# Set-up stage: a short chain of scratch instructions over PSUM banks 0 to 3, xnT2 and ident, on the Vector, Scalar, Tensor and Sync queues

A Trainium2 kernel in raw Bass, reviewed for correctness before it was run.

## The reference

~~~python
import numpy as np
import jax
import jax.numpy as jnp
def _softmax(x, axis=-1):
    return jax.nn.softmax(x, axis=axis)
def _gelu(x):
    return jax.nn.gelu(x, approximate=True)
def _silu(x):
    return jax.nn.silu(x)
def _sigmoid(x):
    return jax.nn.sigmoid(x)
def _layernorm(x, axis=-1, eps=1e-05):
    m = jnp.mean(x, axis=axis, keepdims=True)
    v = jnp.var(x, axis=axis, keepdims=True)
    return (x - m) / jnp.sqrt(v + eps)
def _scatter_add(tgt, idx, src, axis=0):
    return tgt.at[idx].add(src)
def _segment_sum(src, seg, n):
    return jax.ops.segment_sum(src, seg, n)
kernel_name = 'mk_hybrid_d1_jaxref_r4_43a52b'
def setup_inputs(seed: int=0):
    np.random.seed(seed)
    _w = jnp.asarray
    def _L0_attn_a_setup():
        import jax, jax.numpy as jnp
        import numpy as np
        B, S, H_HID, H = (4, 1024, 256, 16)
        D = H_HID // H
        def _gated_deltanet(x, Wq, bq, Wk, bk, Wv, bv, Wbeta, bbeta, Wo, bo):
            batch, seq, _ = x.shape
            q = (x @ Wq + bq).reshape(batch, seq, H, D)
            k = (x @ Wk + bk).reshape(batch, seq, H, D)
            v = (x @ Wv + bv).reshape(batch, seq, H, D)
            k = k / (jnp.linalg.norm(k, axis=-1, keepdims=True) + 1e-06)
            beta = jax.nn.sigmoid(x @ Wbeta + bbeta)[..., None]
            q = jnp.transpose(q, (1, 0, 2, 3))
            k = jnp.transpose(k, (1, 0, 2, 3))
            v = jnp.transpose(v, (1, 0, 2, 3))
            beta = jnp.transpose(beta, (1, 0, 2, 3))
            def _step(Sm, inputs):
                q_t, k_t, v_t, beta_t = inputs
                Sk = jnp.einsum('bhde,bhe->bhd', Sm, k_t)
                delta = v_t - Sk
                Sm = Sm + beta_t[..., None] * jnp.einsum('bhd,bhe->bhde', delta, k_t)
                o_t = jnp.einsum('bhde,bhe->bhd', Sm, q_t)
                return (Sm, o_t)
            S0 = jnp.zeros((batch, H, D, D), dtype=x.dtype)
            _, outputs = jax.lax.scan(_step, S0, (q, k, v, beta))
            outputs = jnp.transpose(outputs, (1, 0, 2, 3)).reshape(batch, seq, H_HID)
            return outputs @ Wo + bo
        key = jax.random.key(seed)
        ks = jax.random.split(key, 12)
        sc = 1.0 / np.sqrt(H_HID)
        return {'x': jax.random.normal(ks[0], (B, S, H_HID), jnp.float32), 'Wq': jax.random.normal(ks[1], (H_HID, H_HID), jnp.float32) * sc, 'bq': jnp.zeros((H_HID,), jnp.float32), 'Wk': jax.random.normal(ks[2], (H_HID, H_HID), jnp.float32) * sc, 'bk': jnp.zeros((H_HID,), jnp.float32), 'Wv': jax.random.normal(ks[3], (H_HID, H_HID), jnp.float32) * sc, 'bv': jnp.zeros((H_HID,), jnp.float32), 'Wbeta': jax.random.normal(ks[4], (H_HID, H), jnp.float32) * sc, 'bbeta': jnp.zeros((H,), jnp.float32), 'Wo': jax.random.normal(ks[5], (H_HID, H_HID), jnp.float32) * sc, 'bo': jnp.zeros((H_HID,), jnp.float32)}
    _L0_attn_a_in = _L0_attn_a_setup()
    def _L0_attn_b_setup():
        import math
        import jax, jax.numpy as jnp
        import numpy as np
        D_MODEL = 256
        N_HEADS = 16
        HEAD_DIM = D_MODEL // N_HEADS
        ROPE_BASE = 10000.0
        EPS = 1e-06
        def rmsnorm(x, w, eps=EPS):
            xf = x.astype(jnp.float32)
            rms = jax.lax.rsqrt(jnp.mean(xf * xf, axis=-1, keepdims=True) + eps)
            return (xf * rms).astype(x.dtype) * w
        def apply_rope(x, cos, sin):
            d2 = x.shape[-1] // 2
            x1, x2 = (x[..., :d2], x[..., d2:])
            c = cos[None, None, :, :]
            s = sin[None, None, :, :]
            return jnp.concatenate([x1 * c - x2 * s, x2 * c + x1 * s], axis=-1)
        key = jax.random.key(seed)
        ks = jax.random.split(key, 7)
        B, T = (2, 512)
        x = jax.random.normal(ks[0], (B, T, D_MODEL), dtype=jnp.float32)
        scale = 1.0 / math.sqrt(D_MODEL)
        Wq = jax.random.normal(ks[1], (D_MODEL, D_MODEL), dtype=jnp.float32) * scale
        Wk = jax.random.normal(ks[2], (D_MODEL, D_MODEL), dtype=jnp.float32) * scale
        Wv = jax.random.normal(ks[3], (D_MODEL, D_MODEL), dtype=jnp.float32) * scale
        Wo = jax.random.normal(ks[4], (D_MODEL, D_MODEL), dtype=jnp.float32) * scale
        q_norm_w = jnp.ones((HEAD_DIM,), dtype=jnp.float32)
        k_norm_w = jnp.ones((HEAD_DIM,), dtype=jnp.float32)
        return {'x': x, 'Wq': Wq, 'Wk': Wk, 'Wv': Wv, 'Wo': Wo, 'q_norm_w': q_norm_w, 'k_norm_w': k_norm_w}
    _L0_attn_b_in = _L0_attn_b_setup()
    def _L0_ffn_setup():
        import jax, jax.numpy as jnp
        import numpy as np
        from jax import lax
        DIM = 256
        INTER = 128
        N_EXPERTS = 16
        TOPK = 4
        ROUTE_SCALE = 2.5
        VOCAB = 8000
        def _silu_and_mul(gu):
            gate, up = jnp.split(gu, 2, axis=-1)
            return jax.nn.silu(gate) * up
        key = jax.random.key(seed)
        ks = jax.random.split(key, 8)
        x = jax.random.normal(ks[0], (2, 128, DIM), dtype=jnp.float32)
        input_ids = jax.random.randint(ks[1], (2, 128), 0, VOCAB)
        s = 0.02
        gate_w = jax.random.normal(ks[2], (N_EXPERTS, DIM), dtype=jnp.float32) * s
        gate_b = jax.random.normal(ks[3], (N_EXPERTS,), dtype=jnp.float32) * s
        w13 = jax.random.normal(ks[4], (N_EXPERTS, 2 * INTER, DIM), dtype=jnp.float32) * s
        w2 = jax.random.normal(ks[5], (N_EXPERTS, DIM, INTER), dtype=jnp.float32) * s
        w13_s = jax.random.normal(ks[6], (2 * INTER, DIM), dtype=jnp.float32) * s
        w2_s = jax.random.normal(ks[7], (DIM, INTER), dtype=jnp.float32) * s
        return {'x': x, 'input_ids': input_ids, 'gate_w': gate_w, 'gate_b': gate_b, 'w13': w13, 'w2': w2, 'w13_s': w13_s, 'w2_s': w2_s}
    _L0_ffn_in = _L0_ffn_setup()
    _d = {'L0_attn_a_x': _L0_attn_a_in['x'], 'L0_attn_a_Wq': _L0_attn_a_in['Wq'], 'L0_attn_a_bq': _L0_attn_a_in['bq'], 'L0_attn_a_Wk': _L0_attn_a_in['Wk'], 'L0_attn_a_bk': _L0_attn_a_in['bk'], 'L0_attn_a_Wv': _L0_attn_a_in['Wv'], 'L0_attn_a_bv': _L0_attn_a_in['bv'], 'L0_attn_a_Wbeta': _L0_attn_a_in['Wbeta'], 'L0_attn_a_bbeta': _L0_attn_a_in['bbeta'], 'L0_attn_a_Wo': _L0_attn_a_in['Wo'], 'L0_attn_a_bo': _L0_attn_a_in['bo'], 'L0_attn_b_Wq': _L0_attn_b_in['Wq'], 'L0_attn_b_Wk': _L0_attn_b_in['Wk'], 'L0_attn_b_Wv': _L0_attn_b_in['Wv'], 'L0_attn_b_Wo': _L0_attn_b_in['Wo'], 'L0_attn_b_q_norm_w': _L0_attn_b_in['q_norm_w'], 'L0_attn_b_k_norm_w': _L0_attn_b_in['k_norm_w'], 'L0_ffn_input_ids': _L0_ffn_in['input_ids'], 'L0_ffn_gate_w': _L0_ffn_in['gate_w'], 'L0_ffn_gate_b': _L0_ffn_in['gate_b'], 'L0_ffn_w13': _L0_ffn_in['w13'], 'L0_ffn_w2': _L0_ffn_in['w2'], 'L0_ffn_w13_s': _L0_ffn_in['w13_s'], 'L0_ffn_w2_s': _L0_ffn_in['w2_s']}
    _x0 = _d['L0_attn_a_x']
    _d['L0_attn_a_x'] = jax.random.normal(jax.random.fold_in(jax.random.key(seed), 1), (16, 512, 256), dtype=_x0.dtype)
    del _x0
    return _d
def reference(L0_attn_a_x, L0_attn_a_Wq, L0_attn_a_bq, L0_attn_a_Wk, L0_attn_a_bk, L0_attn_a_Wv, L0_attn_a_bv, L0_attn_a_Wbeta, L0_attn_a_bbeta, L0_attn_a_Wo, L0_attn_a_bo, L0_attn_b_Wq, L0_attn_b_Wk, L0_attn_b_Wv, L0_attn_b_Wo, L0_attn_b_q_norm_w, L0_attn_b_k_norm_w, L0_ffn_input_ids, L0_ffn_gate_w, L0_ffn_gate_b, L0_ffn_w13, L0_ffn_w2, L0_ffn_w13_s, L0_ffn_w2_s):
    def _L0_attn_a_ref(x, Wq, bq, Wk, bk, Wv, bv, Wbeta, bbeta, Wo, bo):
        import jax, jax.numpy as jnp
        import numpy as np
        B, S, H_HID, H = (4, 1024, 256, 16)
        D = H_HID // H
        def _gated_deltanet(x, Wq, bq, Wk, bk, Wv, bv, Wbeta, bbeta, Wo, bo):
            batch, seq, _ = x.shape
            q = (x @ Wq + bq).reshape(batch, seq, H, D)
            k = (x @ Wk + bk).reshape(batch, seq, H, D)
            v = (x @ Wv + bv).reshape(batch, seq, H, D)
            k = k / (jnp.linalg.norm(k, axis=-1, keepdims=True) + 1e-06)
            beta = jax.nn.sigmoid(x @ Wbeta + bbeta)[..., None]
            q = jnp.transpose(q, (1, 0, 2, 3))
            k = jnp.transpose(k, (1, 0, 2, 3))
            v = jnp.transpose(v, (1, 0, 2, 3))
            beta = jnp.transpose(beta, (1, 0, 2, 3))
            def _step(Sm, inputs):
                q_t, k_t, v_t, beta_t = inputs
                Sk = jnp.einsum('bhde,bhe->bhd', Sm, k_t)
                delta = v_t - Sk
                Sm = Sm + beta_t[..., None] * jnp.einsum('bhd,bhe->bhde', delta, k_t)
                o_t = jnp.einsum('bhde,bhe->bhd', Sm, q_t)
                return (Sm, o_t)
            S0 = jnp.zeros((batch, H, D, D), dtype=x.dtype)
            _, outputs = jax.lax.scan(_step, S0, (q, k, v, beta))
            outputs = jnp.transpose(outputs, (1, 0, 2, 3)).reshape(batch, seq, H_HID)
            return outputs @ Wo + bo
        return _gated_deltanet(x, Wq, bq, Wk, bk, Wv, bv, Wbeta, bbeta, Wo, bo)
    def _L0_attn_b_ref(x, Wq, Wk, Wv, Wo, q_norm_w, k_norm_w):
        import math
        import jax, jax.numpy as jnp
        import numpy as np
        D_MODEL = 256
        N_HEADS = 16
        HEAD_DIM = D_MODEL // N_HEADS
        ROPE_BASE = 10000.0
        EPS = 1e-06
        def rmsnorm(x, w, eps=EPS):
            xf = x.astype(jnp.float32)
            rms = jax.lax.rsqrt(jnp.mean(xf * xf, axis=-1, keepdims=True) + eps)
            return (xf * rms).astype(x.dtype) * w
        def apply_rope(x, cos, sin):
            d2 = x.shape[-1] // 2
            x1, x2 = (x[..., :d2], x[..., d2:])
            c = cos[None, None, :, :]
            s = sin[None, None, :, :]
            return jnp.concatenate([x1 * c - x2 * s, x2 * c + x1 * s], axis=-1)
        B, T, d = x.shape
        H, hd = (N_HEADS, HEAD_DIM)
        q = (x @ Wq).reshape(B, T, H, hd).transpose(0, 2, 1, 3)
        k = (x @ Wk).reshape(B, T, H, hd).transpose(0, 2, 1, 3)
        v = (x @ Wv).reshape(B, T, H, hd).transpose(0, 2, 1, 3)
        q = rmsnorm(q, q_norm_w)
        k = rmsnorm(k, k_norm_w)
        inv_freq = 1.0 / ROPE_BASE ** (jnp.arange(0, hd, 2, dtype=jnp.float32) / hd)
        t = jnp.arange(T, dtype=jnp.float32)
        freqs = jnp.outer(t, inv_freq)
        cos, sin = (jnp.cos(freqs), jnp.sin(freqs))
        q = apply_rope(q, cos, sin)
        k = apply_rope(k, cos, sin)
        scale = 1.0 / math.sqrt(hd)
        attn = jnp.einsum('bhqd,bhkd->bhqk', q, k) * scale
        causal = jnp.triu(jnp.full((T, T), -jnp.inf, dtype=attn.dtype), k=1)
        attn = attn + causal[None, None, :, :]
        attn = jax.nn.softmax(attn, axis=-1)
        out = jnp.einsum('bhqk,bhkd->bhqd', attn, v)
        out = out.transpose(0, 2, 1, 3).reshape(B, T, d)
        return out @ Wo
    def _L0_ffn_ref(x, input_ids, gate_w, gate_b, w13, w2, w13_s, w2_s):
        import jax, jax.numpy as jnp
        import numpy as np
        from jax import lax
        DIM = 256
        INTER = 128
        N_EXPERTS = 16
        TOPK = 4
        ROUTE_SCALE = 2.5
        VOCAB = 8000
        def _silu_and_mul(gu):
            gate, up = jnp.split(gu, 2, axis=-1)
            return jax.nn.silu(gate) * up
        B, S, D = x.shape
        xt = x.reshape(-1, D)
        T = xt.shape[0]
        scores = jax.nn.sigmoid(xt.astype(jnp.float32) @ gate_w.T)
        biased = scores + gate_b
        _, idx = lax.top_k(biased, TOPK)
        w = jnp.take_along_axis(scores, idx, axis=-1)
        w = w / jnp.sum(w, axis=-1, keepdims=True)
        w = w * ROUTE_SCALE
        comb = jnp.zeros((T, N_EXPERTS), jnp.float32)
        comb = comb.at[jnp.arange(T)[:, None], idx].add(w)
        comb = comb.astype(x.dtype)
        def expert_body(y, args):
            w13_e, w2_e, c_e = args
            h = _silu_and_mul(xt @ w13_e.T)
            return (y + c_e[:, None] * (h @ w2_e.T), None)
        y, _ = lax.scan(expert_body, jnp.zeros_like(xt), (w13, w2, comb.T))
        y = y + _silu_and_mul(xt @ w13_s.T) @ w2_s.T
        return y.astype(x.dtype).reshape(B, S, D)
    x = L0_attn_a_x
    x = x + _L0_attn_a_ref(_layernorm(x, axis=-1), L0_attn_a_Wq, L0_attn_a_bq, L0_attn_a_Wk, L0_attn_a_bk, L0_attn_a_Wv, L0_attn_a_bv, L0_attn_a_Wbeta, L0_attn_a_bbeta, L0_attn_a_Wo, L0_attn_a_bo)
    x = x + _L0_ffn_ref(_layernorm(x, axis=-1), L0_ffn_input_ids, L0_ffn_gate_w, L0_ffn_gate_b, L0_ffn_w13, L0_ffn_w2, L0_ffn_w13_s, L0_ffn_w2_s)
    x = x + _L0_attn_b_ref(_layernorm(x, axis=-1), L0_attn_b_Wq, L0_attn_b_Wk, L0_attn_b_Wv, L0_attn_b_Wo, L0_attn_b_q_norm_w, L0_attn_b_k_norm_w)
    x = x + _L0_ffn_ref(_layernorm(x, axis=-1), L0_ffn_input_ids, L0_ffn_gate_w, L0_ffn_gate_b, L0_ffn_w13, L0_ffn_w2, L0_ffn_w13_s, L0_ffn_w2_s)
    return x
_drawn_inputs = setup_inputs
def setup_inputs(seed=0):
    import zlib
    import numpy as np
    out = dict(_drawn_inputs(seed))
    spreads = {'L0_attn_a_bq': (0.0, 0.1),
     'L0_attn_a_bk': (0.0, 0.1),
     'L0_attn_a_bv': (0.0, 0.1),
     'L0_attn_a_bbeta': (0.0, 0.1),
     'L0_attn_a_bo': (0.0, 0.1),
     'L0_attn_b_q_norm_w': (1.0, 0.6),
     'L0_attn_b_k_norm_w': (1.0, 0.6)}
    factors = {'L0_ffn_gate_w': 6.441,
     'L0_ffn_gate_b': 8.0,
     'L0_ffn_w13': 5.396,
     'L0_ffn_w2': 5.378,
     'L0_ffn_w13_s': 6.718,
     'L0_ffn_w2_s': 6.711}
    for name, (base, spread) in spreads.items():
        noise = np.random.default_rng([zlib.crc32(name.encode()), seed]).standard_normal(out[name].shape)
        drawn = base * np.exp(spread * noise) if base else spread * noise
        out[name] = jnp.asarray(drawn.astype(out[name].dtype))
    for name, factor in factors.items():
        out[name] = (out[name] * factor).astype(out[name].dtype)
    return out
~~~

## The kernel before

This version passed the check below.

Parts that the change does not touch are left out, as marked.

~~~python
import math
from collections import Counter
import numpy as np
import concourse.bass as bass
from concourse import mybir
from concourse.alu_op_type import AluOpType as ALU
FP = mybir.dt.float32
BF = mybir.dt.bfloat16
U32, I32 = mybir.dt.uint32, mybir.dt.int32
ACT = mybir.ActivationFunctionType
AX = mybir.AxisListType
NB, SEQ, D, H, HD = 16, 512, 256, 16, 16
NQ = SEQ // 128
NE, INTER = 16, 128
NX = NE + 1
GROUPS = [2, 4, 4, 4, 2]
NG = len(GROUPS)
BATCH0 = [sum(GROUPS[:g]) for g in range(NG + 1)]
GROUP_OF = [g for g, n in enumerate(GROUPS) for _ in range(n)]
ROWS0 = [4 * b for b in BATCH0]
TILES_OF = [n * SEQ * 4 // 128 + NE for n in GROUPS]
TILE0 = [sum(TILES_OF[:g]) for g in range(NG + 1)]
TILES = max(TILES_OF)
# ... lines 24 to 26 left out
BIG = 3.0e38
LIGHT = 0.35
FFN_RATE, PROJECT_RATE, LAST_RATE = 0.40, 0.15, 0.4
PHASE_RATE = {LIGHT: 0.32, 1: 0.32, 2: 0.2, 3: 0.04, 4: 0.3}
# ... lines 31 to 77 left out
def stages():
# ... lines 79 to 484 left out
    def second_tiles():
        for g in range(NG):
# ... lines 487 to 489 left out
            for i in range(n + 9):
                I = TILE0[g] + i
# ... lines 492 to 597 left out
    for b in range(NB):
        main = Strand(attention(b, norms[b]))
        n = 0
        while not main.done:
            phase = main.step()
            turns += 1
            if not grown:
                last.run(LAST_RATE)
                if last.done:
                    grown = True
                    for i in range(4):
                        misc.give(i, "fy", 32)
# ... lines 610 to 626 left out
class Sems(dict):
# ... lines 628 to 630 left out
    def __missing__(self, name):
        self[name] = self.nc.alloc_semaphore("s_" + name)
        return self[name]
def bc(ap, axis, n):
    u = ap.unsqueeze(axis)
    shape = list(u.shape)
    shape[axis] = n
    return u.broadcast_to(shape)
def build(nc, T, out):
    def sb(name, shape, dt=FP):
        return nc.alloc_sbuf_tensor(name, shape, dt)
    def whole(t):
        return t[tuple(slice(None) for _ in t.shape)]
    psum = nc.alloc_psum_tensor("psum", [128, 8, 512], FP)
    x2_dram = nc.dram_tensor("x2_scratch", [NB * SEQ, D], FP, kind="Internal").ap()
    xbuck = [nc.dram_tensor(f"xbuck{i}", [TILES * 128, D], FP, kind="Internal").ap() for i in range(2)]
    ybuck = [nc.dram_tensor(f"ybuck{i}", [TILES * 128, D], FP, kind="Internal").ap() for i in range(2)]
    rows = T["x"].rearrange("(b q p) d -> p b q d", q=NQ, p=128)
    out_rows = out.rearrange("(b q p) d -> p b q d", q=NQ, p=128)
    x2_rows = x2_dram.rearrange("(b q p) d -> p b q d", q=NQ, p=128)
    ident = sb("w_ident", [128, 128])
    identb = sb("identb", [128, 128], BF)
    shared = sb("w_attn", [128, 3120])
    gw, gb = sb("w_gw", [128, 2, NE]), sb("w_gb", [128, NE])
    self32, sel = sb("w_sel", [48, NE]), sb("selb", [48, NE], BF)
    maskb = sb("maskbb", [128, 128], BF)
    region = sb("region", [128, 26624])
    xn = [sb(f"xn{i}", [128, D]) for i in range(2)]
    xnT = [sb(f"xnT{i}", [128, 2, 512]) for i in range(2)]
    xnT2 = sb("xnT2", [128, 2, 512])
    small = [sb(f"small{i}", [128, 4, 16]) for i in range(3)]
    rout = sb("rout0", [128, 4, 136])
    cpart = sb("cpart0", [128, 4, 48], BF)
    combT = [sb(f"combT{i}", [48, 512], BF) for i in range(2)]
    sil = [sb(f"sil{i}", [128, 256]) for i in range(3)]
    hid = [sb(f"hid{i}", [128, 256]) for i in range(3)]
    otc = [sb(f"otc{i}", [128, 2, 128]) for i in range(2)]
    x1 = [sb(f"x1_{i}", [128, 4, D])[:, :, :] for i in range(4)]
    x1.append(xnT2[:, :, :].rearrange("p k (a d) -> p (k a) d", d=D))
    ones, halfpow = sb("ones", [1, 128]), sb("halfpow", [128, 4])
    rec = sb("rec", [128, 3, 512])
    skb, ub = sb("skb", [128, 2, 16]), sb("ub", [128, 2, 16])
    scale2 = [sb(f"scale{g}", [128, 2, 8, 16]) for g in range(2)]
    xo = [sb(f"xo{i}", [128, D])[:, :] for i in range(2)]
    w13T, w2T = sb("w_w13T", [128, NX, 2, 2 * INTER]), sb("w_w2T", [128, NX, D])
    def within(v, shape):
        names = " ".join(f"a{i}" for i in range(len(shape)))
        return v.rearrange(f"p ({names}) -> p {names}", **{f"a{i}": n for i, n in enumerate(shape)})
    def part(at, shape):
        return within(region[:, at:at + math.prod(shape)], shape)
    def partb(at, shape):
        return within(region[:, at:at + math.prod(shape) // 2].bitcast(BF), shape)
    def inshared(at, shape):
        return within(shared[:, at:at + math.prod(shape)], shape)
    wA, bA, woA, boA = inshared(0, [2, 784]), inshared(1568, [784]), inshared(2352, [2, D]), inshared(2864, [D])
    maskf = part(0, [128])
    kq, vo = part(0, [2, 128, 32]), part(8192, [2, 128, 16])
    stage = [part(12288 + g * 6144, [3, 16, 128]) for g in range(2)]
    sq = part(24576, [16, 128])
    S, tk, tq = (rec[:, i, :].rearrange("p (g d e) -> p g d e", g=2, d=16) for i in range(3))
    block = [xnT2[:, 0, :].rearrange("p (j d) -> p j d", j=2)] + [x1[i][:, 0:2, :] for i in (1, 2, 3)]
    blockT = [xnT2[:, 1, :].rearrange("p (k t) -> p k t", k=2)] + [xnT[i][:, :, 0:256] for i in range(2)]
    xo += [part(24576 + i * 256, [D]) for i in range(4)]
    flat2 = [sc.rearrange("p a b h -> p a (b h)") for sc in scale2]
    wB, woB = inshared(0, [2, 768]), inshared(1536, [2, D])
    nw, nws = inshared(2048, [2, 16]), inshared(2080, [2, 16])
    lowerE, thr, tcol, upper32 = (inshared(2112, [NE, NE]), inshared(2368, [NE]), inshared(2384, [1]),
# ... lines 698 to 704 left out
    P = [part(10240 + i * 512, [512]) for i in range(8)]
# ... lines 706 to 740 left out
        return bank[:, 0:4 * NE].rearrange("p (j e) -> p j e", e=NE)
    def bank_of(i):
        return psum[:, i, :]
    def tiles_in(src):
        return block[src[1]] if src[0] == "block" else x1[src[1]]
    def halves(v):
        return v.rearrange("p (s h e) -> p s h e", s=2, e=16)
    def heads(v):
        return v.rearrange("p (s e) -> p s e", e=16)
    order = stages()
    s = Sems(nc)
    def scan_at(q, t):
        return 1 + 896 * q + (7 * t - 2 if t else 0)
    def scan_end(q):
        return 1 + 896 * (q + 1)
    def in_use(z):
        return ((2, 6)[z % 2], z - 1) if z < 24 else (2, z)
    def rows_before(g, slot):
        return 64 * ((ROWS0[g] + 1 - slot) // 2)
    def tensor():
        pe = Eng(nc.tensor)
        e = nc.tensor
        regs = [[e.alloc_register(f"expert{i}_{k}") for k in range(4)] for i in range(4)]
        expert = {}
        for name, *u in order:
            if name == "setup":
                pe.wait_ge(s["d_ident"], 16)
            elif name == "ln_turn":
                v, i0, i1, mi, mf = u
                pe.wait_ge(s["xn"], v)
                pe.wait_ge(s[mf[0]], mf[1])
                for i, x in enumerate((xn[i0], xn[i1])):
                    for k in range(2):
                        c = i * 256 + k * 128
                        o = e.transpose(psum[:, mi, c:c + 128], x[:, k * 128:(k + 1) * 128], ident[:, :])
                o.then_inc(s["tr"], 1)
            elif name in ("p_kq", "p_v"):
                m, xi, xt, mi, mf = u
                cols, w = (slice(0, 512), 512) if name == "p_kq" else (slice(512, 784), 272)
                j = slice((m % 2) * 128, (m % 2) * 128 + 128)
                pe.wait_ge(s["xt"], xt)
                pe.wait_ge(s["d_wA"], 32)
                pe.wait_ge(s["set"], 4)
                pe.wait_ge(s[mf[0]], mf[1])
                for k in range(2):
                    e.matmul(psum[:, mi, 0:w], blockT[xi][:, k, j], wA[:, k, cols], start=(k == 0), stop=False)
                o = e.matmul(psum[:, mi, 0:w], ones[:, :], bA[0:1, cols], start=False, stop=True)
                o.then_inc(s["pkm" if name == "p_kq" else "pvm"], 1)
            elif name == "l_turn":
                q, i, mi, mf = u
                g, slot, e0 = i // 12, i % 12 // 4, 4 * (i % 4)
                pe.wait_ge(s["bpool"], 4 * (2 * q + g) + 4)
                pe.wait_ge(s[mf[0]], mf[1])
                for j in range(4):
                    o = e.transpose(psum[:, mi, j * 128:(j + 1) * 128], stage[g][:, slot, e0 + j, :], ident[:, :])
                o.then_inc(s["ldt"], 1)
            elif name == "u_turn":
# ... lines 798 to 800 left out
                for j in range(4):
                    o = e.transpose(psum[:, mi, j * 128:(j + 1) * 128], vo[:, i // 4, :, 4 * (i % 4) + j], ident[:, :])
                o.then_inc(s["ult"], 1)
            elif name == "o_turn":
# ... lines 805 to 808 left out
                for k in range(2):
                    o = e.transpose(psum[:, mi, k * 128:(k + 1) * 128], x1[n][:, j, k * 128:(k + 1) * 128], ident[:, :])
                o.then_inc(s["ot"], 1)
            elif name == "o_proj":
# ... lines 813 to 974 left out
            elif name == "r_count":
# ... lines 976 to 981 left out
                pe.wait_ge(s[mf[0]], mf[1])
                e.matmul(psum[:, mi, 0:n], upper, flat[:, 0:n], start=True, stop=False, skip_group_check=True)
                for i in range(1, nj):
                    e.matmul(psum[:, mi, i * NE:n], onesb, flat[:, 0:n - i * NE], start=False, stop=(i == nj - 1),
                             skip_group_check=True)
                for j in range(nj):
                    o = e.matmul(psum[:, mi, n:n + NE], onesb, chosen[:, j, :], start=(j == 0), stop=(j == nj - 1),
                                 skip_group_check=True)
                o.then_inc(s["rct"], 1)
            elif name == "r_expert":
# ... lines 992 to 994 left out
                pe.wait_ge(s[mf[0]], mf[1])
                o = e.matmul(psum[0:1, mi, 0:n], ecol[0:n, :], ident[0:n, 0:n], start=True, stop=True)
                o.then_inc(s["rex"], 1)
            elif name == "t_in":
# ... lines 999 to 1006 left out
            elif name == "t_turn":
# ... lines 1008 to 1010 left out
                for k in range(2):
                    o = e.transpose(psum[:, mi, k * 128:(k + 1) * 128], xg[I % 5][:, k * 128:(k + 1) * 128], ident[:, :])
                o.then_inc(s["xT"], 1)
            elif name == "t_up":
                I, mi, mf = u
                pe.wait_ge(s["xe"], I + 1)
                pe.wait_ge(s[mf[0]], mf[1])
                for k in range(2):
                    o = e.matmul(psum[:, mi, 0:256], xgT[I % 2][:, k, :],
                                 w13T[:, bass.ds(expert[I], 1), k, :].rearrange("p a b -> p (a b)"),
                                 start=(k == 0), stop=(k == 1))
                o.then_inc(s["f1"], 1)
            elif name == "t_hturn":
                I, hi, mi, mf = u
                pe.wait_ge(s["tg"], 2 * I + 2)
                pe.wait_ge(s[mf[0]], mf[1])
                e.transpose(psum[:, mi, 0:128], hid[hi][:, 0:128], ident[:, :]).then_inc(s["th"], 1)
            elif name == "t_down":
                I, mi, mf = u
                pe.wait_ge(s["he"], I + 1)
                pe.wait_ge(s[mf[0]], mf[1])
                o = e.matmul(psum[:, mi, 0:D], hT[I % 2],
                             w2T[:, bass.ds(expert.pop(I), 1), :].rearrange("p a b -> p (a b)"), start=True, stop=True)
                o.then_inc(s["f2"], 1)
    def vector():
        dv = Eng(nc.vector)
        e = nc.vector
        def multiply_up(si, bank, lo, n):
            return e.scalar_tensor_tensor(sil[si][:, 0:n], sil[si][:, 0:n], 1.0, bank[:, lo:lo + n], ALU.add, ALU.mult)
        for name, *u in order:
            if name == "setup":
                e.memset(S[:, :, :, :], 0.0).then_inc(s["scan"], 1)
            elif name == "ln_stat":
                src, ready, p, si, sf, v = u
                xt, st = tiles_in(src), small[si]
                dv.wait_ge(s[ready[0]], ready[1])
                dv.wait_ge(s[sf[0]], sf[1])
                for i, j in enumerate((p, p + 1)):
                    e.bn_stats(st[:, j, 0:6], xt[:, j, :]).then_inc(s["st"], 1)
                    dv.wait_ge(s["st"], v - 3 + 2 * i)
                    e.bn_aggr(st[:, j, 6:8], st[:, j, 0:6]).then_inc(s["st"], 1)
            elif name == "p_sum":
                k, i = u
                n = slice(32 * i, 32 * i + 32)
                dv.wait_ge(s["bact"], 3 * k + 2)
                e.tensor_reduce(flat2[k % 2][:, 1, n], sq[:, :, n].rearrange("p e n -> p n e"), AX.X,
                                ALU.add).then_inc(s["bred"], 1)
            elif name == "p_norm":
                k, = u
                f = flat2[k % 2][:, 1, :]
                dv.wait_ge(s["bpool"], 4 * k + 1)
                e.reciprocal(f, f).then_inc(s["brec"], 1)
            elif name == "l_turn":
                q, i, mi, mf = u
                if i % 2:
                    g, slot, e0 = i // 12, i % 12 // 4, 4 * (i % 4)
                    dst = kq[:, g, :, slot * 16 + e0:slot * 16 + e0 + 4] if slot < 2 else vo[:, g, :, e0:e0 + 4]
                    dv.wait_ge(s["ldt"], 24 * q + i + 1)
                    dv.wait_ge(s["set"], 3)
                    if slot == 2:
                        dv.wait_ge(s["ult"], 8 * q)
                    e.tensor_copy(dst, psum[:, mi, :].rearrange("p (e t) -> p t e", e=4)).then_inc(s["ldd"], 1)
            elif name == "step":
                q, t, third = u
                c = scan_at(q, t)
                lag = 2 if t else 0
                ktt = bc(kq[:, :, t, 0:16], 2, 16)
                if third == 0:
                    if t == 0:
# ... lines 1080 to 1083 left out
                    if t:
                        e.tensor_tensor(tq[:, :, :, :], S[:, :, :, :], bc(kq[:, :, t - 1, 16:32], 2, 16),
                                        ALU.mult).then_inc(s["scan"], 1)
                    dv.wait_ge(s["scan"], c + 1)
# ... lines 1088 to 1093 left out
                elif third == 1:
                    dv.wait_ge(s["scan"], c + 3 + lag)
                    e.tensor_tensor(tk[:, :, :, :], bc(ub[:, :, :], 3, 16), ktt, ALU.mult).then_inc(s["scan"], 1)
                else:
                    dv.wait_ge(s["scan"], c + 4 + lag)
                    e.tensor_tensor(S[:, :, :, :], S[:, :, :, :], tk[:, :, :, :], ALU.add).then_inc(s["scan"], 1)
            elif name == "step_out":
                q, = u
                dv.wait_ge(s["scan"], scan_end(q) - 2)
                e.tensor_tensor(tq[:, :, :, :], S[:, :, :, :], bc(kq[:, :, 127, 16:32], 2, 16),
                                ALU.mult).then_inc(s["scan"], 1)
                dv.wait_ge(s["scan"], scan_end(q) - 1)
# ... lines 1106 to 1152 left out
            elif name == "h_comb":
                h, = u
                dv.wait_ge(s["hd"], 7 * h + 6)
                e.tensor_tensor(r_c2, r_cb, bc(r_sm[:, :, 1], 2, NE), ALU.mult).then_inc(s["hd"], 1)
            elif name == "f_gate":
                h, c, x, gi, si = u
# ... lines 1159 to 1166 left out
            elif name == "f_hid":
                h, c, x, gi, si, hi, hf = u
                dv.wait_ge(s["fw"], 32 * h + 16 * c + min(x + 1, NE))
                dv.wait_ge(s[hf[0]], hf[1])
                if h >= 12:
# ... lines 1172 to 1195 left out
            elif name == "s_norm":
# ... lines 1197 to 1199 left out
                dv.wait_ge(s["qkc"], i + 1)
                e.tensor_tensor(hh, hh, bc(rm[:, i % 4, :], 2, 16), ALU.mult).then_inc(s["spn"], 1)
            elif name == "s_rope":
                i, ai, af, bi, bf = u
# ... lines 1204 to 1208 left out
                dv.wait_ge(s[bf[0]], bf[1])
                e.tensor_tensor(av, qv, bc(cw[:, j, :, :], 2, 16), ALU.mult).then_inc(s["spr"], 1)
                for a in range(2):
                    dst, src = slice(8 * a, 8 * a + 8), slice(8 - 8 * a, 16 - 8 * a)
# ... lines 1213 to 1221 left out
            elif name == "s_mid":
                i, ci = u
                hh, cm = heads(qkr[i % 4]), comb3[ci]
                dv.wait_ge(s["r1"], 2 * i + 1)
                e.tensor_copy(cm[:, 0:16, 3:6, :], bc(hh[:, 0:16, :], 2, 3)).then_inc(s["ma"], 1)
                dv.wait_ge(s["ma"], 2 * i + 2)
                e.tensor_tensor(hh, hh, cm[:, :, 4, :], ALU.subtract).then_inc(s["r1"], 1)
            elif name == "s_lo":
# ... lines 1230 to 1232 left out
                e.tensor_copy(cm[:, 0:16, 6:8, :], bc(hh[:, 0:16, :], 2, 2))
                e.tensor_copy(cm[:, 16:32, 2:8:3, :], bc(hh[:, 16:32, :], 2, 2)).then_inc(s["lo"], 1)
            elif name == "s_out":
                i, n, t, mi = u
# ... lines 1237 to 1242 left out
            elif name == "m_max":
# ... lines 1244 to 1247 left out
                e.tensor_reduce(mx[:, qt, h0:h0 + nh], psum[:, mi, 0:nh * n].rearrange("p (a k) -> p a k", a=nh), AX.X,
                                ALU.max, negate=True).then_inc(s["mx"], 1)
            elif name == "m_part":
                k, i = u
# ... lines 1252 to 1261 left out
            elif name == "c_norm":
# ... lines 1263 to 1268 left out
                dv.wait_ge(s["pt2"], max(i - 1, 0))
                e.tensor_tensor(heads(o), heads_of[:, :, 0:16], bc(us, 2, 16), ALU.mult).then_inc(s["pn"], 1)
            elif name == "c_add":
                i, mi = u
# ... lines 1273 to 1288 left out
            elif name == "g_pick":
# ... lines 1290 to 1302 left out
                dv.wait_ge(s["gd"], 8 * b + 6)
                e.tensor_tensor(r_cb, r_cb, bc(r_sm[:, :, 1], 2, NE), ALU.mult).then_inc(s["gd"], 1)
                dv.wait_ge(s["gd"], 8 * b + 7)
                e.tensor_scalar(cq[:, four, :], r_cb, 2.5, None, ALU.mult).then_inc(s["gd"], 1)
# ... lines 1307 to 1321 left out
            elif name == "r_tiles":
# ... lines 1323 to 1326 left out
                dv.wait_ge(s["rv"], RV0[g] + 1)
                e.tensor_tensor(wide3, bc(n16, 2, NE), bc(thr, 1, NE), ALU.is_gt).then_inc(s["rv"], 1)
                dv.wait_ge(s["rv"], RV0[g] + 2)
                e.tensor_reduce(tl, wide3, AX.X, ALU.add).then_inc(s["rv"], 1)
            elif name == "r_base":
                g, = u
                dv.wait_ge(s["rv"], RV0[g] + 3)
                e.tensor_tensor(wide3, bc(tl, 1, NE), lowerE, ALU.mult).then_inc(s["rv"], 1)
                dv.wait_ge(s["rv"], RV0[g] + 4)
                e.tensor_reduce(base, wide3, AX.X, ALU.add).then_inc(s["rv"], 1)
# ... lines 1337 to 1339 left out
            elif name == "r_key":
# ... lines 1341 to 1343 left out
                e.tensor_tensor(key[:, 0:nj, :], psum[:, mi, 0:nj * NE].rearrange("p (j e) -> p j e", e=NE),
                                bc(base1, 1, nj), ALU.add).then_inc(s["rv"], 1)
                dv.wait_ge(s["rv"], RV0[g] + 8)
                e.tensor_tensor(key[:, 0:nj, :], key[:, 0:nj, :], chosen[:, 0:nj, :], ALU.mult).then_inc(s["rv"], 1)
            elif name == "r_ends":
# ... lines 1349 to 1354 left out
                dv.wait_ge(s["rv"], RV0[g] + 11)
                e.tensor_scalar(ecol[0:n, :], ecol[0:n, :], float(NE - 1), None, ALU.min).then_inc(s["rv"], 1)
            elif name == "r_place":
                g, j0 = u
# ... lines 1359 to 1374 left out
            elif name == "r_weight":
# ... lines 1376 to 1379 left out
                dv.wait_ge(s["rv"], c)
                e.tensor_tensor(eq, bc(key[:, four, :], 2, 4), bc(m8[:, four, 0:4], 3, NE), ALU.is_equal).then_inc(s["rv"], 1)
                dv.wait_ge(s["rv"], c + 1)
                e.tensor_tensor(eq, eq, bc(cq[:, four, :], 2, 4), ALU.mult).then_inc(s["rv"], 1)
                dv.wait_ge(s["rv"], c + 2)
                e.tensor_reduce(ck[g % 2][:, four, :], eq, AX.X, ALU.add).then_inc(s["rv"], 1)
            elif name == "t_gate":
                I, mi, si, sf, hi, hf = u
                dv.wait_ge(s["t1"], I + 1)
                multiply_up(si, bank_of(mi), 0, 128).then_inc(s["tg"], 1)
                dv.wait_ge(s["tg"], 2 * I + 1)
                dv.wait_ge(s[hf[0]], hf[1])
                e.scalar_tensor_tensor(hid[hi][:, 0:128], sil[si][:, 0:128], 0.5, psum[:, mi, 128:256], ALU.mult,
                                       ALU.mult).then_inc(s["tg"], 1)
            elif name == "y_sum":
                g, J = u
                a, j = acc[J % 2], J - ROWS0[g]
                dv.wait_ge(s[f"ai{J % 2}"], 16 * (J // 2) + 16)
                dv.wait_ge(s["rv"], RV0[g + 1])
                for k in range(4):
                    y = 4 * J + k
                    dv.wait_ge(s[f"yg{y % 5}"], 16 * (y // 5) + 16)
                    if k:
                        dv.wait_ge(s["ysum"], y)
                    e.scalar_tensor_tensor(a, yg[y % 5], ck[g % 2][:, j, k:k + 1], a, ALU.mult,
                                           ALU.add).then_inc(s["ysum"], 1)
    def scalar():
        ac = Eng(nc.scalar)
        e = nc.scalar
        for name, *u in order:
            if name == "ln_norm":
                src, ready, p, si, rs, keep, v, (i0, f0), (i1, f1) = u
                xt, st = tiles_in(src), small[si]
                ac.wait_ge(s["rs"], rs)
                ac.wait_ge(s[ready[0]], ready[1])
                ac.wait_ge(s[f0[0]], f0[1])
                e.activation(xn[i0][:, :], xt[:, p, :], ACT.Identity, bias=st[:, p, 11:12], scale=st[:, p, 9:10])
                ac.wait_ge(s[f1[0]], f1[1])
                if p == 2 and keep is not None:
                    ac.wait_ge(s["keep"], keep + 1)
                e.activation(xn[i1][:, :], xt[:, p + 1, :], ACT.Identity, bias=st[:, p + 1, 11:12],
                             scale=st[:, p + 1, 9:10]).then_inc(s["xn"], 1)
            elif name == "ln_out":
                t, n, p, mi, xi, xf = u
                dst = (xnT if n == 4 else blockT)[xi][:, :, p * 128:(p + 2) * 128]
                ac.wait_ge(s["tr"], t)
                ac.wait_ge(s[xf[0]], xf[1])
                e.activation(dst.rearrange("p k (j t) -> p j k t", j=2),
                             bank_of(mi).rearrange("p (j k t) -> p j k t", j=2, k=2), ACT.Copy).then_inc(s["xt"], 1)
            elif name in ("p_q_out", "p_k_out", "p_v_out"):
                m, mi = u
                q, g, b = m // 16, m // 8 % 2, m % 8
                hv = slice(b * 16, b * 16 + 16)
                slot = {"p_q_out": 1, "p_k_out": 0, "p_v_out": 2}[name]
                lo = 256 if slot == 0 else 0
                ac.wait_ge(s["pvm" if slot == 2 else "pkm"], m + 1)
                if q:
# ... lines 1437 to 1534 left out
            elif name == "s_hi":
# ... lines 1536 to 1540 left out
                e.activation(cm[:, 0:16, 0:3, :], bc(hh[:, 0:16, :], 2, 3), ACT.Copy)
                e.activation(cm[:, 16:32, 0:8:3, :], bc(hh[:, 16:32, :], 2, 3), ACT.Copy).then_inc(s["sph"], 1)
            elif name == "s_mid":
                i, ci = u
                hh, cm = heads(qkr[i % 4]), comb3[ci]
                ac.wait_ge(s["r1"], 2 * i + 1)
                e.activation(cm[:, 16:32, 1:8:3, :], bc(hh[:, 16:32, :], 2, 3), ACT.Copy).then_inc(s["ma"], 1)
            elif name == "s_out":
                i, n, t, mi = u
# ... lines 1550 to 1562 left out
            elif name == "w_exp":
# ... lines 1564 to 1566 left out
                ac.wait_ge(s["pv"], max(w - 7, 0))
                e.activation(P[w % 8][:, 0:n], psum[:, mi, 0:n], ACT.Exp, scale=HD ** -0.5).then_inc(s["we"], 1)
            elif name == "w_out":
                k, = u
# ... lines 1571 to 1579 left out
            elif name == "g_score":
                b, mi, rf = u
                ac.wait_ge(s["glg"], b + 1)
                ac.wait_ge(s[rf[0]], rf[1])
                e.activation(r_sc, logits(bank_of(mi)), ACT.Tanh, scale=0.5).then_inc(s["gth"], 1)
            elif name == "g_act":
                z, mi, si, sf = u
                ac.wait_ge(s["gu"], z + 1)
                ac.wait_ge(s[sf[0]], sf[1])
                e.activation(sil[si][:, :], psum[:, mi, 0:256], ACT.Tanh, scale=0.5).then_inc(s["gs"], 1)
            elif name == "x_row":
                g, J = u
# ... lines 1592 to 1595 left out
                e.activation(srow[J % 2], x1[(b + 4) % 5][:, J % 4, :], ACT.Identity, bias=stq[:, j, 1:2],
                             scale=stq[:, j, 0:1]).then_inc(s["row"], 1)
            elif name == "t_turned":
                I, mi = u
# ... lines 1600 to 1603 left out
            elif name == "t_gate":
                I, mi, si, sf, hi, hf = u
                ac.wait_ge(s["f1"], I + 1)
                ac.wait_ge(s[sf[0]], sf[1])
                e.activation(sil[si][:, 0:128], psum[:, mi, 0:128], ACT.Tanh, scale=0.5).then_inc(s["t1"], 1)
            elif name == "t_hturned":
                I, mi = u
# ... lines 1611 to 1618 left out
    def gpsimd():
        po = Eng(nc.gpsimd)
        e = nc.gpsimd
        for name, *u in order:
            if name == "setup":
                po.wait_ge(s["d_ident"], 16)
                e.tensor_copy(identb[:, :], ident[:, :]).then_inc(s["set"], 1)
                po.wait_ge(s["d_set"], 96)
                e.tensor_copy(sel[:, :], self32[:, :]).then_inc(s["set"], 1)
# ... lines 1628 to 1654 left out
            elif name == "p_norm":
# ... lines 1656 to 1659 left out
                po.wait_ge(s["bpool"], 4 * k + 2)
                e.tensor_tensor(st[:, 0, :, :], st[:, 0, :, :], bc(f[:, 1, :], 1, 16), ALU.mult).then_inc(s["bpool"], 1)
                e.tensor_tensor(st[:, 2, :, :], st[:, 2, :, :], bc(f[:, 0, :], 1, 16), ALU.mult).then_inc(s["bpool"], 1)
            elif name == "ffn_setup":
                e.memset(x1[0][:, :, :], 0.0).then_inc(s["zero"], 1)
# ... lines 1665 to 1668 left out
            elif name == "h_score":
# ... lines 1670 to 1673 left out
                if h >= 12:
                    e.tensor_scalar(r_sc, r_sc, 0.5, 0.5, ALU.mult, ALU.add).then_inc(s["hts"], 1)
                    po.wait_ge(s["hts"], h - 11)
                e.tensor_tensor(r_bi[:, :, 0:16], r_sc, bc(gb[:, :], 1, 4), ALU.add).then_inc(s["hbi"], 1)
            elif name == "h_comb":
                h, = u
# ... lines 1680 to 1692 left out
            elif name == "second_setup":
# ... lines 1694 to 1697 left out
                e.memset(onesb, 1.0).then_inc(s["bset"], 1)
                e.tensor_tensor(cw, bc(cosT[:, :, :], 2, 2), bc(nw, 1, NQ), ALU.mult).then_inc(s["bset"], 1)
                e.tensor_tensor(sw, bc(sinT[:, :, :], 2, 2), bc(nws, 1, NQ), ALU.mult).then_inc(s["bset"], 1)
                e.memset(vb, 0.0).then_inc(s["bset"], 1)
                po.wait_ge(s["bset"], 6)
# ... lines 1703 to 1705 left out
            elif name == "g_score":
# ... lines 1707 to 1711 left out
                po.wait_ge(s["gpo"], 2 * b + 1)
                e.tensor_tensor(r_bi[:, :, 0:16], r_sc, bc(gb[:, :], 1, 4), ALU.add).then_inc(s["gpo"], 1)
            elif name == "x_move":
                g, J = u
                po.wait_ge(s["row"], J + 1)
                if g < 2:
                    po.wait_ge(s["d_zero"], 640)
                else:
                    po.wait_ge(s["xT"], TILE0[g - 1])
                for k in range(4):
                    e.indirect_dma_start(
                        xbuck[g % 2], bass.IndirectOffsetOnAxis(ap=posu[g % 2][:, J - ROWS0[g], k:k + 1], axis=0),
                        srow[J % 2], None).then_inc(s[f"move{J % 2}"], 16)
            elif name == "y_in":
                g, J = u
                for i in range(2):
                    po.wait_ge(s[f"yr{i}"], 16 * ((TILE0[g + 1] + 1 - i) // 2))
                for k in range(4):
                    y = 4 * J + k
                    po.wait_ge(s["ysum"], max(y - 4, 0))
                    e.indirect_dma_start(
                        yg[y % 5], None, ybuck[g % 2][0:TILES_OF[g] * 128, :],
                        bass.IndirectOffsetOnAxis(ap=posu[g % 2][:, J - ROWS0[g], k:k + 1],
                                                  axis=0)).then_inc(s[f"yg{y % 5}"], 16)
    def sync():
        sp = Eng(nc.sync)
        e = nc.sync
        for name, *u in order:
            if name == "setup":
                e.dma_start(whole(ident), T["ident"]).then_inc(s["d_ident"], 16)
                e.dma_start(wA, T["wA"]).then_inc(s["d_wA"], 16)
                e.dma_start(bA, T["bA"]).then_inc(s["d_wA"], 16)
                e.dma_start(woA, T["woA"]).then_inc(s["d_set"], 16)
                e.dma_start(boA, T["boA"]).then_inc(s["d_set"], 16)
                e.dma_start(whole(gw), T["gw"]).then_inc(s["d_set"], 16)
                e.dma_start(whole(gb), T["gb"]).then_inc(s["d_set"], 16)
                e.dma_start(whole(self32), T["sel"]).then_inc(s["d_set"], 16)
                e.dma_start(maskf, T["maskb"]).then_inc(s["d_set"], 16)
            elif name == "p_in":
                n, bi, bf = u
                b0 = n % 8 * 2
                sp.wait_ge(s[bf[0]], bf[1])
                e.dma_start(block[bi], rows[:, b0:b0 + 2, n // 8, :]).then_inc(s[f"px{bi}"], 16)
            elif name == "ffn_setup":
                e.dma_start(whole(w13T), T["w13T"]).then_inc(s["d_ffn"], 16)
                e.dma_start(whole(w2T), T["w2T"]).then_inc(s["d_ffn"], 16)
            elif name == "zero":
                i, r = u
                sp.wait_ge(s["zero"], 1)
                e.dma_start(xbuck[i][r:r + 512, :].rearrange("(p j) d -> p j d", p=128),
                            x1[0][:, :, :]).then_inc(s["d_zero"], 16)
            elif name == "o_in":
                r, q, n, j, oi, of, v = u
                sp.wait_ge(s[of[0]], of[1])
                e.dma_start(xo[oi], rows[:, 4 * n + j, q, :]).then_inc(s[f"xo{oi}"], 16)
            elif name == "f_store":
                h, = u
                q, n = h // 4, h % 4
                sp.wait_ge(s["fy"], 2 * h + 2)
                e.dma_start(x2_rows[:, 4 * n:4 * n + 4, q, :], x1[n][:, :, :]).then_inc(s[f"x2_{n}"], 16)
            elif name == "second_setup":
                sp.wait_ge(s["oadd"], 64)
                e.dma_start(wB, T["wB"]).then_inc(s["d_b"], 16)
                e.dma_start(woB, T["woB"]).then_inc(s["d_b"], 16)
# ... lines 1776 to 1784 left out
            elif name == "b_in":
                b, = u
                n = (b + 4) % 5
                if b >= 5:
                    sp.wait_ge(s["gres"], 2 * (b - 5) + 2)
                    sp.wait_ge(s["row"], 4 * (b - 5) + 4)
                elif b:
                    sp.wait_ge(s[f"x2_{n}"], 64)
                sp.wait_ge(s[f"x2_{b // 4}"], 64)
                e.dma_start(x1[n], x2_rows[:, b, :, :]).then_inc(s[f"in{n}"], 16)
            elif name == "g_res":
                z, mi = u
                b, c = z // 2, z % 2
                sp.wait_ge(s["gres"], z + 1)
                e.dma_start(x2_rows[:, b, 2 * c:2 * c + 2, :], res).then_inc(s["d_res"], 16)
            elif name == "t_in":
                g, I = u
                for i in range(2):
                    sp.wait_ge(s[f"move{i}"], rows_before(g + 1, i))
                sp.wait_ge(s["xT"], max(I - 4, 0))
                e.dma_start(xg[I % 5], xbuck[g % 2][(I - TILE0[g]) * 128:(I - TILE0[g] + 1) * 128, :]).then_inc(
                    s[f"xg{I % 5}"], 16)
            elif name == "t_out":
                g, I, mi = u
                sp.wait_ge(s["yo"], I + 1)
                if g >= 2:
                    sp.wait_ge(s["ysum"], 4 * ROWS0[g - 1])
                e.dma_start(ybuck[g % 2][(I - TILE0[g]) * 128:(I - TILE0[g] + 1) * 128, :], yrow[I % 2]).then_inc(
                    s[f"yr{I % 2}"], 16)
            elif name == "y_in":
                g, J = u
                sp.wait_ge(s["d_res"], 16 * (2 * (J // 4) + J % 4 // 2 + 1))
                if J >= 2:
                    sp.wait_ge(s[f"ao{J % 2}"], 16 * (J // 2))
                e.dma_start(acc[J % 2], x2_rows[:, J // 4, J % 4, :]).then_inc(s[f"ai{J % 2}"], 16)
            elif name == "y_sum":
                g, J = u
                sp.wait_ge(s["ysum"], 4 * J + 4)
                e.dma_start(out_rows[:, J // 4, J % 4, :], acc[J % 2]).then_inc(s[f"ao{J % 2}"], 16)
            elif name == "end":
                sp.wait_ge(s["ao0"], 16 * 32)
                sp.wait_ge(s["ao1"], 16 * 32)
    sync()
    tensor()
# ... lines 1829 to 1831 left out
def constants():
    c = {"ident": np.eye(128, dtype=np.float32)}
    c["sel"] = np.tile(np.eye(NE, dtype=np.float32), (3, 1))
    e = np.arange(NE)
    c["lowerE"] = np.tile((e[None, :] < e[:, None]).astype(np.float32).reshape(1, -1), (128, 1))
    c["sel4"] = np.zeros((128, 4), np.float32)
    c["sel4"][0:12] = np.tile(np.eye(4, dtype=np.float32), (3, 1))
    c["thr"] = np.tile(128 * np.arange(NE, dtype=np.float32)[None], (128, 1))
# ... lines 1840 to 1850 left out
def kernel(**inputs):
    import concourse.bacc as bacc
    from concourse.bass_utils import run_bass_kernel_spmd
    I = {k: np.asarray(v) for k, v in inputs.items()}
# ... lines 1855 to 1876 left out
    T = {k: nc.dram_tensor("in_" + k, v.shape, mybir.dt.from_np(v.dtype), kind="ExternalInput").ap()
         for k, v in arrays.items()}
    out = nc.dram_tensor("out", (NB * SEQ, D), FP, kind="ExternalOutput").ap()
# ... lines 1880 to 1883 left out
~~~

## The change

Before the main work starts, the set-up stage now exercises several instruction forms once on throwaway data. They are a fused add and min-reduce out of PSUM, a min against a broadcast operand over four banks, an Exp that reads four banks, four 17-row matmuls that start at partitions 0, 32, 64 and 96, and a DMA that writes every 32nd partition. A new semaphore `junk` hands the chain from engine to engine, and `junk0` orders the two memsets. The scratch data sits in `xnT2` and PSUM banks 0 to 3, which the real work fills later, so the rest of the kernel should compute as before.

~~~diff
--- before.py
+++ after.py
@@ -666,8 +666,9 @@
     hid = [sb(f"hid{i}", [128, 256]) for i in range(3)]
     otc = [sb(f"otc{i}", [128, 2, 128]) for i in range(2)]
     x1 = [sb(f"x1_{i}", [128, 4, D])[:, :, :] for i in range(4)]
     x1.append(xnT2[:, :, :].rearrange("p k (a d) -> p (k a) d", d=D))
+    ones2 = sb("ones2", [128, 8])
     ones, halfpow = sb("ones", [1, 128]), sb("halfpow", [128, 4])
     rec = sb("rec", [128, 3, 512])
     skb, ub = sb("skb", [128, 2, 16]), sb("ub", [128, 2, 16])
     scale2 = [sb(f"scale{g}", [128, 2, 8, 16]) for g in range(2)]
@@ -764,8 +765,12 @@
         expert = {}
         for name, *u in order:
             if name == "setup":
                 pe.wait_ge(s["d_ident"], 16)
+                pe.wait_ge(s["junk"], 3)
+                for i in range(4):
+                    o = e.matmul(psum[:, i, 0:512], ident[32 * i:32 * i + 17, :], xnT2[32 * i:32 * i + 17, 0, :], start=True, stop=True)
+                o.then_inc(s["junk"], 1)
             elif name == "ln_turn":
                 v, i0, i1, mi, mf = u
                 pe.wait_ge(s["xn"], v)
                 pe.wait_ge(s[mf[0]], mf[1])
@@ -1039,8 +1044,15 @@
             return e.scalar_tensor_tensor(sil[si][:, 0:n], sil[si][:, 0:n], 1.0, bank[:, lo:lo + n], ALU.add, ALU.mult)
         for name, *u in order:
             if name == "setup":
                 e.memset(S[:, :, :, :], 0.0).then_inc(s["scan"], 1)
+                e.memset(psum[:, 0:4, :], 0.0).then_inc(s["junk0"], 1)
+                e.memset(xnT2[:, :, :], 0.0).then_inc(s["junk0"], 1)
+                dv.wait_ge(s["junk0"], 2)
+                dv.wait_ge(s["d_ident"], 16)
+                e.tensor_tensor_reduce(psum[:, 0, 0:384], psum[:, 0, 0:384], xnT2[:, 0, 0:384], -1.0, 3e38, ALU.add, ALU.min, ones2[:, 0:1]).then_inc(s["junk"], 1)
+                dv.wait_ge(s["junk"], 1)
+                e.tensor_tensor(psum[:, 0:4, 0:128], psum[:, 0:4, 0:128], bc(ident[:, :], 1, 4), ALU.min).then_inc(s["junk"], 1)
             elif name == "ln_stat":
                 src, ready, p, si, sf, v = u
                 xt, st = tiles_in(src), small[si]
                 dv.wait_ge(s[ready[0]], ready[1])
@@ -1405,8 +1417,10 @@
                                            ALU.add).then_inc(s["ysum"], 1)
     def scalar():
         ac = Eng(nc.scalar)
         e = nc.scalar
+        ac.wait_ge(s["junk"], 2)
+        e.activation(xnT2[:, 0, 0:512].rearrange("p (a b) -> p a b", a=4), psum[:, 0:4, 0:128], ACT.Exp, scale=0.25).then_inc(s["junk"], 1)
         for name, *u in order:
             if name == "ln_norm":
                 src, ready, p, si, rs, keep, v, (i0, f0), (i1, f1) = u
                 xt, st = tiles_in(src), small[si]
@@ -1738,8 +1752,10 @@
         e = nc.sync
         for name, *u in order:
             if name == "setup":
                 e.dma_start(whole(ident), T["ident"]).then_inc(s["d_ident"], 16)
+                sp.wait_ge(s["junk"], 4)
+                e.dma_start(xnT2[16:128:32, 0, :], ident[0:4, :].rearrange("p (a b) -> p a b", a=1).broadcast_to([4, 4, 128])).then_inc(s["junk"], 16)
                 e.dma_start(wA, T["wA"]).then_inc(s["d_wA"], 16)
                 e.dma_start(bA, T["bA"]).then_inc(s["d_wA"], 16)
                 e.dma_start(woA, T["woA"]).then_inc(s["d_set"], 16)
                 e.dma_start(boA, T["boA"]).then_inc(s["d_set"], 16)
~~~

## The check

The check is the build for the chip, then a run in the instruction-level simulator with its race detector on. The run must end, and the outputs must be finite and agree with the reference within bounds. The ways it can end:

A. it passes
B. a data race: two accesses to the same memory (SBUF, PSUM or DRAM) that nothing orders, a PSUM bank conflict among them
C. a semaphore race: a wait that different increments can meet, or an increment or clear that is not ordered with a wait and can change what the wait sees
D. deadlock or hang: instructions wait on each other for ever, whether the build finds the cycle, the simulator stops, or the run times out
E. NaN or inf turns up in an output or on the way
F. wrong values: finite, but they differ from the reference by more than the check allows
G. a read of memory that was never written or still holds another tile's data, or an access out of bounds
H. the build refuses the kernel: no space, an operand or instruction that the hardware rules do not allow, or a check of the builder such as low-precision accumulation
I. the chip stops the program with an error

## The review, before the run

**Semaphore counts.** `junk0` gets two increments from the DVE memsets, and DVE waits for 2. `junk` is raised by the reduce (1), the min (2), the Exp (3), the last matmul (4) and the DMA (20). The waits are DVE 1, ACT 2, PE 3 and SP 4. Each increment before the DMA's is issued only after the wait on the one before it, so no wait can be met by the wrong increment. The DMA adds its 16 after all four waits have passed.

**Deadlock.** The chain needs only `d_ident`, and SP issues that DMA before `sp.wait_ge(s["junk"], 4)`. The later `d_wA` and `d_set` loads are delayed but not part of a cycle.

**PSUM banks 0 to 3.** Both memsets are complete before the reduce. The min follows the reduce through `junk` 1, the Exp follows the min, and PE writes only after the Exp has read. Every later user reads after a later PE write, and PE writes land in order. The four row tiles write four different banks, and each matmul has `start=True`, so stale written-bits do not matter. Each DVE instruction has at most one PSUM input.

**xnT2 on the compute engines.** The memset fills both halves before any read. ACT overwrites half 0 after the reduce has read it, and PE reads rows 32i to 32i+16 after the Exp. `blockT[0]`, which is half 1, is first written by ACT, and ACT has already waited for `junk` 2. This is safe.

**xnT2 on the DMA side (least trusted).** The new transfer writes `xnT2[16:128:32, 0, :]`, that is partitions 16, 48, 80 and 112, all 512 floats of half 0. It signals with `.then_inc(s["junk"], 16)`, taking `junk` from 4 to 20. The largest wait on `junk` anywhere is 4, so no wait on `junk` shows that this DMA has landed.

The same bytes are `block[0]`, defined as `xnT2[:, 0, :].rearrange(...)`. The main path fills that with `e.dma_start(block[bi], rows[...])` behind `sp.wait_ge(s[bf[0]], bf[1])`. That unchanged wait names a semaphore from the old scheme and cannot cover `junk` 20. `ln_stat` on DVE and `ln_norm` on ACT then read the block after `px0`.

Both DMAs are issued from SP. The Trainium skill page "DMA: Bandwidth & Descriptors" says that sharing a queue or engine does not order two DMAs, and that only a wait on the first one's full completion count does. By its rule for the engine count, the four-partition transfer uses 4 engines and a 128-partition block load uses 16, so the two do not even share all rings. If the scratch rows land late, rows of ident replace real x rows at those four partitions. This is a write-write race on `xnT2`. It escapes only if the detector treats one issuing queue as ordered.

**Build risks.**
- The DMA source has shape [4, 4, 128] and the destination [4, 512]. Counts agree at 2048, but every other plain DMA shown has equal shapes.
- Matmul operands start at partition 96 with 17 rows. The skill page on TensorE allows starts of 0/32/64/96, but the builder may be stricter.
- `tensor_tensor_reduce` appears nowhere else in the shown kernel.
- `ones2` adds 32 bytes per partition. The shown allocations come to about 227.8 thousand bytes of 229,376, so space is tight, though the addition is tiny.

**Numerics.** The values are 0, -0, Exp(0) = 1 and finite sums. `ones2` is written and never read. The main arithmetic is unchanged.

Chances: A 13%, B 56%, C 5%, D 2%, E 1%, F 2%, G 2%, H 18%, I 1%.

Forecast: B.

## The result

The version failed with a data race.

~~~text
RaceCondition: Single-core race (core 0)
WRITE(xnT2) without proper synchronization with prior op WRITE(xnT2) that updates s_junk to 20, but this WRITE only waited on s_junk >= 4. Both are SDMA packets (numbered per (queue, engine) ring, over the whole run, in the order their producers registered them): prior is packets on HWDGE queue of SP (qSPDynamicHW) engines 0,1,2,3 (#1 on engine 0); current is packets on HWDGE queue of SP (qSPDynamicHW) engines 0,1,2,3,4,5,6,7,8,9,10,11,12,13,14,15 (#10 on engine 0): the two DMAs spray these bytes over their engines differently (or the simulator does not know which engine moves which byte of on [cut]
Prior Instruction I-51 :  SP DMACopy wait:S[s_junk]>=4 out=[dt.float32@xnT2_set+16384:[[32768, 4], [128, 4], [1, 128]]] in=[dt.float32@w_ident_set:[[128, 4], [0, 4], [1, 128]]] queue=qSPDynamicHW mode=Copy oob_is_err=True cce_op=AluOpType.bypass single_packet=False ant_dge_precooked=False  update:S[s_junk]+=16
Current Instruction I-60 :  SP DMACopy out=[dt.float32@xnT2_set:[[1024, 128], [256, 2], [1, 256]]] in=[dt.float32@in_x_set:[[256, 128], [131072, 2], [1, 256]]] queue=qSPDynamicHW mode=Copy oob_is_err=True cce_op=AluOpType.bypass single_packet=False ant_dge_precooked=True  update:S[s_px0]+=16
~~~

## Why

**The lines.** In the set-up branch of `sync()`, the new DMA writes four rows of `xnT2` and signals `junk`:

`e.dma_start(xnT2[16:128:32, 0, :], ...).then_inc(s["junk"], 16)`

The chain before it leaves `junk` at 4: reduce 1, min 2, Exp 3, last matmul 4. This DMA takes it to 20. The largest wait on `junk` in the change is `sp.wait_ge(s["junk"], 4)`, so nothing ever waits for `junk` 20.

**The second writer.** `block[0]` is `xnT2[:, 0, :].rearrange("p (j d) -> p j d", j=2)`, the same half of the same tensor. The `p_in` branch fills it with `e.dma_start(block[bi], rows[:, b0:b0 + 2, n // 8, :])`.

The message's current instruction is that load. Its source starts at offset 0 of `in_x`, which needs `n // 8 == 0` and `n % 8 == 0`, so it is the load with n = 0. It updates `s_px0`, so bi = 0. It is printed without any wait.

**The overlap.** One partition of `xnT2` holds 1024 floats. The prior write starts at 16384 = 16 × 1024 and steps 32768 = 32 × 1024. It covers partitions 16, 48, 80 and 112, 512 floats each. The current write covers the first 512 floats of all 128 partitions, so every byte of the scratch write is written again.

**Why one queue does not order them.** After I-51, the set-up code issues eight loads: wA, bA, woA, boA, gw, gb, self32 and maskf. That fits the load being I-60. SP issues in that order, but issue order is not landing order.

The tool puts the scratch DMA on engines 0 to 3 and the load on engines 0 to 15. The Trainium skill's page "DMA: Bandwidth & Descriptors" spreads a 128-partition transfer by engine = 8·(p >> 6) + ((p >> 2) & 7). Partitions 16 and 48 then fall on engine 4, and 80 and 112 on engine 12. The scratch write of those rows runs on engines 0 to 3, so by that formula the two writers of each byte share no ring. The same page says nothing orders DMAs across engines.

On `junk`, SP had waited only for 4, which is the value before the scratch DMA's own increment. That is the sentence the tool prints: prior "updates s_junk to 20", current "only waited on s_junk >= 4".

**Repair.** None is shown. The smallest one the evidence supports is this line on SP, directly after the scratch DMA (not run):

`sp.wait_ge(s["junk"], 20)`

It is a cure and not a mask: 20 is the full completion count, so the rows have landed before SP issues any later load. Readers behind `px0` are then ordered as well, because that load is issued after the wait. It adds no cycle, since the scratch DMA needs only `junk` 4. Waiting later, just before the first load of `block[0]`, would serve too and stall SP less (not run).

The memsets, the reduce, the min, the Exp, the matmuls and `ones2` have no part in this report. `junk0` orders the two new memsets before the reduce, and the steps from `junk` 1 to 4 order the reduce, the min, the Exp and the matmuls.

**Not settled.** The report names one pair of accesses. Whether another fault waits behind it, and whether the outputs would have been wrong without the detector, no run shows.

## On a chip

It can do harm on a chip: if the scratch rows land after the load and before the layernorm reads the block, four partitions of x hold rows of `ident`, and the layernorm reads them with no error raised. This rests on a skill page, the DMA page cited above, which orders DMAs only through the full completion count; no chip run is shown, and with eight loads issued in between the bad order may be rare.

## The review in hindsight

The forecast was right, and so was the place. The deciding step was to compare the new DMA's final count with the waits: "The largest wait on `junk` anywhere is 4". The review then followed the alias to `block[0]` and refused to take the shared SP queue as an order. The engine counts of 4 and 16 that it derived are the ones the tool printed.

One step stopped short. The review wrote "so the two do not even share all rings" and left a way out: "It escapes only if the detector treats one issuing queue as ordered." The partition-to-engine formula on the page it cited would have narrowed that. It puts partitions 16, 48, 80 and 112 of the block load on engines 4 and 12, while a transfer with k = 4 uses engines 0 to 3. The contested bytes then share no ring at all, so even a detector that trusts ring order would have no order to find.

The build risks it listed did not come about: the message shows the two DMA patterns with matching dimensions, and the run reached the simulator.

## What to carry to other kernels

When a change adds a DMA into a buffer that later code fills again, find the wait that reaches the DMA's full count, here 20 and not 4, and check that it stands before the next writer or reader. If no wait needs the count that a DMA's increment brings its semaphore to, that increment does not order the DMA before anything, even when lower counts of the same semaphore order earlier steps. Two DMAs from one issuing engine that write the same bytes are not ordered by that: a transfer over 4 partitions and one over 128 can put the same bytes on different DMA engines. Follow every alias of the scratch buffer, because the second writer may use another name.
